# A change to a kernel

A Trainium2 kernel in Tile for eight cores. Each change is traced through the code before it is run; then its result is given, and at the end why.

## The inputs

From the reference program:

~~~python
kernel_name = 'mk_xattn_ffn_d1_seqx_r4_693b3c'
~~~

The reference program's inputs, by name, type and shape, before any split over the cores:

~~~text
x: bfloat16 [8, 512, 256]
ctx_1024: bfloat16 [8, 512, 256]
L0_xattn_Wq: bfloat16 [256, 256]
L0_xattn_Wkv: bfloat16 [256, 512]
L0_xattn_Wout: bfloat16 [256, 256]
L0_xattn_bout: bfloat16 [256]
L0_ffn_q_node_w: bfloat16 [15, 256]
L0_ffn_q_node_b: bfloat16 [15]
L0_ffn_q_w1: bfloat16 [16, 256, 64]
L0_ffn_q_b1: bfloat16 [16, 64]
L0_ffn_q_w2: bfloat16 [16, 64, 256]
L0_ffn_q_b2: bfloat16 [16, 256]
L0_ffn_k_node_w: bfloat16 [15, 256]
L0_ffn_k_node_b: bfloat16 [15]
L0_ffn_k_w1: bfloat16 [16, 256, 64]
L0_ffn_k_b1: bfloat16 [16, 64]
L0_ffn_k_w2: bfloat16 [16, 64, 256]
L0_ffn_k_b2: bfloat16 [16, 256]
L0_ffn_v_node_w: bfloat16 [15, 256]
L0_ffn_v_node_b: bfloat16 [15]
L0_ffn_v_w1: bfloat16 [16, 256, 64]
L0_ffn_v_b1: bfloat16 [16, 64]
L0_ffn_v_w2: bfloat16 [16, 64, 256]
L0_ffn_v_b2: bfloat16 [16, 256]
~~~

## The kernel

This version passes the check below.

~~~python
import numpy as np
import ml_dtypes
from contextlib import ExitStack
from concourse import mybir
import concourse.bass as bass
F32 = mybir.dt.float32
BF = mybir.dt.bfloat16
FP = mybir.dt.float16
I32 = mybir.dt.int32
A = mybir.ActivationFunctionType
O = mybir.AluOpType
AX = mybir.AxisListType
PSUM = bass.MemoryType.PSUM
BIG = float(2.0 ** 100)
SHIFT = 2.0
TREES = ("q", "k", "v")
def input_shard_spec():
    m = ("core_a", "core_b", "hbm")
    return {"x": (m, None, None), "ctx_1024": (m, None, None)}
def _tree_tables():
    mask = np.zeros((48, 3, 8, 128), np.float32)
    sel = np.zeros((48, 48), np.float32)
    for leaf in range(16):
        cur, col = 0, np.zeros(16, np.float32)
        for lev in range(4):
            bit = (leaf >> (3 - lev)) & 1
            col[cur] = 1.0 if bit else -1.0
            col[15] -= 1.0 if bit else 0.0
            cur = 2 * cur + 1 + bit
        for t in range(3):
            c, half = leaf // 2, leaf % 2
            mask[t * 16:t * 16 + 16, t, c, half * 64:half * 64 + 64] = BIG * col[:, None]
            col3 = col.copy()
            col3[15] += 1.0
            sel[t * 16:t * 16 + 16, t * 16 + leaf] = col3
    return mask.reshape(48, -1), sel
def kernel(tc, ins, outs):
    nc = tc.nc
    bf = ml_dtypes.bfloat16
    mask_np, sel_np = _tree_tables()
    idn = np.zeros((128, 129), np.float32)
    idn[:, 0:128] = np.eye(128)
    idn[:, 128] = -1.0 * (np.arange(128) // 16 % 2 == 1)
    mask_d = nc.inline_tensor(mask_np.astype(bf), name="masktab")
    sel_d = nc.inline_tensor(sel_np.astype(bf), name="seltab")
    idn_d = nc.inline_tensor(idn, name="idn")
    idb_d = nc.inline_tensor(np.eye(128, dtype=bf), name="idb")
    idf_d = nc.inline_tensor(np.eye(128, dtype=np.float16), name="idf")
    with ExitStack() as es:
        W = es.enter_context(tc.tile_pool(name="w", bufs=1))
        D = es.enter_context(tc.tile_pool(name="d", bufs=1))
        T = es.enter_context(tc.tile_pool(name="t", bufs=2))
        PP = es.enter_context(tc.tile_pool(name="pp", bufs=4))
        psS = es.enter_context(tc.tile_pool(name="psS", bufs=2, space=PSUM))
        psO = es.enter_context(tc.tile_pool(name="psO", bufs=1, space=PSUM))
        psM = es.enter_context(tc.tile_pool(name="psM", bufs=3, space=PSUM))
        x = D.tile([128, 4, 256], BF, name="x")
        ctx = D.tile([128, 4, 256], BF, name="ctx")
        idb = W.tile([128, 128], BF, name="idb")
        idf = W.tile([128, 128], FP, name="idf")
        ident = W.tile([128, 129], F32, name="ident")
        wq = W.tile([128, 2, 256], BF, name="wq")
        wkv = W.tile([128, 2, 512], BF, name="wkv")
        wo = W.tile([128, 2, 256], BF, name="wo")
        bo = W.tile([128, 256], BF, name="bo")
        nc.sync.dma_start(out=x[:], in_=ins["x"][0].rearrange("(t p) d -> p t d", p=128))
        nc.scalar.dma_start(out=idb[:], in_=idb_d[:, :])
        nc.scalar.dma_start(out=ctx[:], in_=ins["ctx_1024"][0].rearrange("(t p) d -> p t d", p=128))
        nc.sync.dma_start(out=wkv[:], in_=ins["L0_xattn_Wkv"][:, :].rearrange("(p k) n -> p k n", k=2))
        nc.sync.dma_start(out=ident[:], in_=idn_d[:, :])
        nc.scalar.dma_start(out=wq[:], in_=ins["L0_xattn_Wq"][:, :].rearrange("(p k) n -> p k n", k=2))
        nc.sync.dma_start(out=idf[:], in_=idf_d[:, :])
        nc.sync.dma_start(out=wo[:], in_=ins["L0_xattn_Wout"][:, :].rearrange("(p k) n -> p k n", k=2))
        nc.gpsimd.dma_start(out=bo[:], in_=ins["L0_xattn_bout"][:].rearrange("(a n) -> a n", a=1).to_broadcast([128, 256]))
        warm = W.tile([128, 512], BF, name="warm")
        nc.vector.memset(warm[:], 0.0)
        pw = psM.tile([128, 512], F32, name="pm")
        for i in range(6):
            nc.tensor.matmul(pw[:], warm[:, 0:128], warm[:], start=True, stop=True)
        nwt = W.tile([48, 256], BF, name="nwt")
        nb = W.tile([48, 1], BF, name="nb")
        b2 = W.tile([128, 3, 256], BF, name="b2")
        b1 = W.tile([128, 3, 8], BF, name="b1")
        w1s = W.tile([128, 3, 16, 2, 64], BF, name="w1s")
        w1 = W.tile([128, 3, 2, 16, 64], BF, name="w1")
        w2 = W.tile([128, 3, 8, 256], BF, name="w2")
        mask = W.tile([128, 3, 8, 128], BF, name="mask")
        selw = W.tile([128, 48], BF, name="selw")
        wqd = W.tile([128, 2, 16, 2, 16], BF, name="wqd")
        wkd = W.tile([128, 2, 16, 2, 16], BF, name="wkd")
        wk4 = wkv[:, :, 0:256].rearrange("p k (h d) -> p k h d", h=16)
        wq4 = wq[:].rearrange("p k (h d) -> p k h d", h=16)
        for u in range(2):
            for k in range(2):
                nc.gpsimd.tensor_copy(wkd[:, k, :, u, :], wk4[:, k])
        for u in range(2):
            for k in range(2):
                nc.gpsimd.tensor_scalar(wqd[:, k, :, u, :], wq4[:, k], 0.25, 0.0, op0=O.mult, op1=O.add)
        V = D.tile([128, 8, 16, 17], FP, name="V")
        gT = D.tile([128, 4, 128], FP, name="gT")
        selT = D.tile([128, 4, 128], FP, name="selT")
        nc.gpsimd.memset(V[:, :, :, 16:17], 1.0)
        nc.gpsimd.memset(nwt[:], 0.0)
        nc.gpsimd.memset(nb[:], 1.0)
        nc.gpsimd.memset(b2[:], 0.0)
        nc.gpsimd.memset(mask[:].bitcast(I32), 0.0)
        nc.gpsimd.memset(selw[:].bitcast(I32), 0.0)
        nc.gpsimd.memset(gT[:].bitcast(I32), 0.0)
        nc.gpsimd.memset(selT[:].bitcast(I32), 0.0)
        for t, n in enumerate(TREES):
            nc.gpsimd.dma_start(out=nwt[t * 16:t * 16 + 15, :], in_=ins[f"L0_ffn_{n}_node_w"][:, :])
            with nc.allow_non_contiguous_dma(reason="small bias vectors"):
                nc.gpsimd.dma_start(out=nb[t * 16:t * 16 + 15, :], in_=ins[f"L0_ffn_{n}_node_b"][:].rearrange("(n a) -> n a", a=1))
                nc.sync.dma_start(out=b1[:, t, :], in_=ins[f"L0_ffn_{n}_b1"][:, :].rearrange("(c l) h -> (l h) c", l=2))
            nc.gpsimd.dma_start(out=b2[t * 16:t * 16 + 16, t, :], in_=ins[f"L0_ffn_{n}_b2"][:, :])
        nc.sync.dma_start(out=selw[0:48, :], in_=sel_d[:, :])
        nc.sync.dma_start(out=mask[0:48], in_=mask_d[:, :].rearrange("p (t c j) -> p t c j", t=3, c=8))
        for t, n in enumerate(TREES):
            nc.sync.dma_start(out=w1s[:, t], in_=ins[f"L0_ffn_{n}_w1"][:, :, :].rearrange("l (p k) h -> p l k h", k=2))
            nc.sync.dma_start(out=w2[:, t], in_=ins[f"L0_ffn_{n}_w2"][:, :, :].rearrange("(c l) h o -> (l h) c o", l=2))
        nshift = W.tile([128, 1], F32, name="nshift")
        nc.vector.memset(nshift[:], -SHIFT)
        epsc = W.tile([128, 1], F32, name="epsc")
        nc.vector.memset(epsc[:], 1e-5)
        xnT = D.tile([128, 2, 512], FP, name="xnT")
        xnL = D.tile([128, 2, 512], FP, name="xnL")
        ctxT = D.tile([128, 2, 512], BF, name="ctxT")
        qx = D.tile([128, 4, 512], FP, name="qx")
        kT = D.tile([128, 4, 1024], FP, name="kT")
        nwT = W.tile([128, 2, 48], BF, name="nwT")
        st = D.tile([128, 4, 6], F32, name="st")
        mv = D.tile([128, 4, 2], F32, name="mv")
        lv = D.tile([128, 4], F32, name="lv")
        rs = D.tile([128, 4], F32, name="rs")
        for t in range(4):
            nc.vector.bn_stats(st[:, t, :], x[:, t, :])
        for t in range(4):
            nc.vector.bn_aggr(mv[:, t, :], st[:, t, :])
        nc.scalar.activation(lv[:], mv[:, :, 1], A.Ln, bias=epsc[:])
        nc.scalar.activation(rs[:], lv[:], A.Exp, scale=-0.5)
        for t in range(4):
            pt = psM.tile([128, 2, 128], BF, name="pm")
            for k in range(2):
                nc.tensor.transpose(pt[:, k, :], ctx[:, t, k::2], idb[:])
            nc.scalar.copy(ctxT[:, :, t * 128:t * 128 + 128], pt[:])
        xf = D.tile([128, 4, 256], F32, name="xf")
        for t in range(4):
            c = slice(t * 128, t * 128 + 128)
            nc.vector.tensor_scalar(xf[:, t, :], x[:, t, :], mv[:, t, 0:1], rs[:, t:t + 1], op0=O.subtract, op1=O.mult)
            pt = psM.tile([128, 2, 128], F32, name="pm")
            for k in range(2):
                nc.tensor.transpose(pt[:, k, :], xf[:, t, k::2], ident[:, 0:128])
            nc.scalar.copy(xnT[:, :, c], pt[:])
            nc.vector.tensor_tensor(xnL[:, :, c], pt[:], xnT[:, :, c], op=O.subtract)
        def proj_group(g):
            wkg = [wkd[:, k, 4 * g:4 * g + 4].rearrange("p h u d -> p (h u d)") for k in range(2)]
            wqg = [wqd[:, k, 4 * g:4 * g + 4].rearrange("p h u d -> p (h u d)") for k in range(2)]
            ps = psS.tile([128, 2, 512], F32, name="s")
            for k in range(2):
                nc.tensor.matmul(ps[:, 0, :], wkg[k], ctxT[:, k, :], start=(k == 0), stop=(k == 1))
            nc.vector.tensor_copy(kT[:, g, 0:512], ps[:, 0, :])
            for i, (k, src) in enumerate(((0, xnT), (1, xnT), (0, xnL), (1, xnL))):
                nc.tensor.matmul(ps[:, 1, :], wqg[k], src[:, k, :], start=(i == 0), stop=(i == 3))
            qh = T.tile([128, 512], FP, name="qh")
            nc.scalar.copy(qh[:], ps[:, 1, :])
            nc.vector.scalar_tensor_tensor(qx[:, g, :], qh[:], ident[:, 128:129], ps[:, 1, :], op0=O.mult, op1=O.add)
            pk = psM.tile([128, 512], F32, name="pm")
            for k in range(2):
                nc.tensor.matmul(pk[:], wkg[k], xnT[:, k, :], start=(k == 0), stop=(k == 1))
            nc.scalar.copy(kT[:, g, 512:1024], pk[:])
        def proj_v(kb):
            src = ctxT if kb < 4 else xnT
            c0 = (kb % 4) * 128
            ps = psM.tile([128, 256], F32, name="pm")
            for k in range(2):
                nc.tensor.matmul(ps[:], src[:, k, c0:c0 + 128], wkv[:, k, 256:512], start=(k == 0), stop=(k == 1))
            nc.vector.tensor_copy(V[:, kb, :, 0:16], ps[:].rearrange("p (h d) -> p h d", h=16))
        for g in range(4):
            proj_group(g)
            proj_v(2 * g)
            proj_v(2 * g + 1)
        ptn = psM.tile([128, 2, 48], BF, name="pm")
        for k in range(2):
            nc.tensor.transpose(ptn[:, k, :], nwt[:, k::2], idb[0:48, 0:48])
        nc.vector.tensor_copy(nwT[:], ptn[:])
        b1f = W.tile([128, 3, 8], F32, name="b1f")
        nc.gpsimd.tensor_copy(b1f[:], b1[:])
        nbneg = W.tile([48, 1], F32, name="nbneg")
        nc.gpsimd.tensor_scalar(nbneg[:], nb[:], -1.0, 0.0, op0=O.mult, op1=O.add)
        xb = D.tile([128, 4, 256], F32, name="xb")
        for t in range(4):
            nc.gpsimd.tensor_add(xb[:, t], x[:, t], bo[:])
        for t in range(3):
            nc.gpsimd.tensor_copy(w1[:, t].bitcast(I32).rearrange("p k l h -> p l k h"), w1s[:, t].bitcast(I32))
        x1 = D.tile([128, 4, 256], F32, name="x1")
        q2T = D.tile([128, 2, 512], FP, name="q2T")
        k2T = D.tile([128, 2, 512], FP, name="k2T")
        v2 = D.tile([128, 4, 256], FP, name="v2")
        def attn(t):
            po = psO.tile([128, 16, 17], F32, name="po")
            first = [True]
            prev = None
            def av(P, units, jp):
                for u, (g, kb) in enumerate(units):
                    for b in range(2):
                        h = 4 * g + 2 * jp + b
                        nc.tensor.matmul(po[:, h, :], P[:, b, u, :], V[:, kb, h, :], start=first[0], stop=True,
                                         skip_group_check=True)
                        first[0] = False
            for jp in range(2):
                lst = [(g, kb) for g in range(4) for kb in range(5 + t)]
                for f in range(0, len(lst), 4):
                    units = lst[f:f + 4]
                    s = psS.tile([128, 2, 4, 128], F32, name="s")
                    for u, (g, kb) in enumerate(units):
                        for b in range(2):
                            r = 32 * (2 * jp + b)
                            nc.tensor.matmul(s[:, b, u, :], kT[r:r + 32, g, kb * 128:kb * 128 + 128],
                                             qx[r:r + 32, g, t * 128:t * 128 + 128], start=True, stop=True,
                                             skip_group_check=True)
                    P = PP.tile([128, 2, 4, 128], FP, name="P")
                    nc.scalar.activation(P[:], s[:], A.Exp, bias=nshift[:])
                    for u, (g, kb) in enumerate(units):
                        if kb == 4 + t:
                            nc.gpsimd.affine_select(P[:, :, u, :], P[:, :, u, :], pattern=[[0, 2], [1, 128]],
                                                    compare_op=O.is_ge, fill=0.0, base=0, channel_multiplier=-1)
                    if prev is not None:
                        av(*prev)
                    prev = (P, units, jp)
                    yield
            av(*prev)
            rd = T.tile([128, 16], F32, name="rd")
            nc.vector.reciprocal(rd[:], po[:, :, 16])
            o = T.tile([128, 16, 16], F32, name="o")
            nc.vector.tensor_tensor(o[:], po[:, :, 0:16], rd[:].unsqueeze(2).to_broadcast([128, 16, 16]), op=O.mult)
            pt = psM.tile([128, 2, 128], F32, name="pm")
            of = o[:].rearrange("p h d -> p (h d)")
            for k in range(2):
                nc.tensor.transpose(pt[:, k, :], of[:, k::2], ident[:, 0:128])
            oT = T.tile([128, 2, 2, 128], FP, name="oT")
            nc.scalar.copy(oT[:, 0], pt[:])
            nc.vector.tensor_tensor(oT[:, 1], pt[:], oT[:, 0], op=O.subtract)
            ps = psM.tile([128, 256], F32, name="pm")
            for i in range(2):
                for k in range(2):
                    nc.tensor.matmul(ps[:], oT[:, i, k, :], wo[:, k, :], start=(i + k == 0), stop=(i + k == 2))
            nc.vector.tensor_tensor(x1[:, t, :], ps[:], xb[:, t, :], op=O.add)
            yield
        def ffn(t):
            tok = slice(t * 128, t * 128 + 128)
            st2 = T.tile([128, 6], F32, name="st2")
            mv2 = T.tile([128, 2], F32, name="mv2")
            lv2 = T.tile([128, 1], F32, name="lv2")
            rs2 = T.tile([128, 1], F32, name="rs2")
            nc.vector.bn_stats(st2[:], x1[:, t, :])
            nc.vector.bn_aggr(mv2[:], st2[:])
            nc.scalar.activation(lv2[:], mv2[:, 1:2], A.Ln, bias=epsc[:])
            nc.scalar.activation(rs2[:], lv2[:], A.Exp, scale=-0.5)
            xn2 = T.tile([128, 256], F32, name="xn2")
            nc.vector.tensor_scalar(xn2[:], x1[:, t, :], mv2[:, 0:1], rs2[:], op0=O.subtract, op1=O.mult)
            yield
            pt = psM.tile([128, 2, 128], F32, name="pm")
            for k in range(2):
                nc.tensor.transpose(pt[:, k, :], xn2[:, k::2], ident[:, 0:128])
            xT = T.tile([128, 2, 2, 128], FP, name="xT")
            nc.scalar.copy(xT[:, 0], pt[:])
            nc.vector.tensor_tensor(xT[:, 1], pt[:], xT[:, 0], op=O.subtract)
            yield
            ps = psM.tile([48, 128], F32, name="pm")
            for i in range(2):
                for k in range(2):
                    nc.tensor.matmul(ps[:], nwT[:, k, :], xT[:, i, k, :], start=(i + k == 0), stop=(i + k == 2))
            nc.vector.tensor_scalar(gT[0:48, t, :], ps[:], nbneg[:], None, op0=O.is_ge)
            yield
            ps = psM.tile([48, 128], F32, name="pm")
            nc.tensor.matmul(ps[:], selw[:], gT[:, t, :], start=True, stop=True)
            nc.vector.tensor_scalar(selT[0:48, t, :], ps[:], 0.0, None, op0=O.max)
            hids = {}
            def l1(tr):
                hid = T.tile([128, 8, 128], FP, name="hid", bufs=3)
                hids[tr] = hid
                for g in range(2):
                    ph = psM.tile([128, 4, 128], F32, name="pm")
                    for i in range(4):
                        c = 4 * g + i
                        nc.tensor.matmul(ph[:, i, :], mask[:, tr, c, :], gT[:, t, :], start=True, stop=False)
                        for k in range(2):
                            nc.tensor.matmul(ph[:, i, :], w1[:, tr, k, 2 * c:2 * c + 2, :].rearrange("p l h -> p (l h)"),
                                             xT[:, 0, k, :], start=False, stop=(k == 1))
                        if i == 1:
                            yield
                    hb = T.tile([128, 4, 128], FP, name="hb")
                    nc.vector.scalar_tensor_tensor(hb[:], ph[:], -30000.0,
                                                   b1f[:, tr, 4 * g:4 * g + 4].unsqueeze(2).to_broadcast([128, 4, 128]),
                                                   op0=O.max, op1=O.add)
                    nc.vector.tensor_scalar(hid[:, 4 * g:4 * g + 4, :], hb[:], 0.0, None, op0=O.max)
                    yield
            def l2(tr):
                hid = hids[tr]
                if tr < 2:
                    pq = psM.tile([128, 2, 128], F32, name="pm")
                    for oc in range(2):
                        nc.tensor.matmul(pq[:, oc, :], b2[:, tr, oc * 128:oc * 128 + 128], selT[:, t, :], start=True, stop=False)
                        for c in range(8):
                            nc.tensor.matmul(pq[:, oc, :], w2[:, tr, c, oc * 128:oc * 128 + 128], hid[:, c, :],
                                             start=False, stop=(c == 7))
                        yield
                    dst = q2T if tr == 0 else k2T
                    nc.vector.tensor_copy(dst[:, :, tok], pq[:])
                else:
                    pq = psM.tile([128, 256], F32, name="pm")
                    nc.tensor.matmul(pq[:], selT[:, t, :], b2[:, 2, :], start=True, stop=False)
                    for c in range(8):
                        nc.tensor.matmul(pq[:], hid[:, c, :], w2[:, 2, c, :], start=False, stop=(c == 7))
                        if c == 3:
                            yield
                    nc.vector.tensor_copy(v2[:, t, :], pq[:])
                yield
            yield from l1(0)
            yield from l1(1)
            yield from l2(0)
            yield from l1(2)
            yield from l2(1)
            yield from l2(2)
        def step(g, n):
            for _ in range(n):
                if next(g, "end") == "end":
                    return
        NSTEP = 25
        fg, left, owed = None, 0, 0.0
        for t in range(4):
            nfill = 2 * (5 + t) + 1
            for _ in attn(t):
                if fg is not None:
                    owed += NSTEP / nfill
                    step(fg, int(owed))
                    owed -= int(owed)
            if fg is not None:
                for _ in fg:
                    pass
            fg = ffn(t)
        for _ in fg:
            pass
        every = [D.tile([128, 8, 256], BF, name=f"every{t}") for t in range(4)]
        res = [D.tile([128, 256], BF, name=f"res{t}") for t in range(4)]
        with tc.collective(replica_groups=[list(range(8))], shared_outs=[e[:] for e in every], sems=4) as cc:
            for t in range(4):
                s2 = psM.tile([128, 512], F32, name="pm")
                for oc in range(2):
                    nc.tensor.matmul(s2[:], q2T[:, oc, t * 128:t * 128 + 128], k2T[:, oc, :], start=(oc == 0), stop=(oc == 1))
                mx = T.tile([128, 1], F32, name="mx")
                nc.vector.tensor_reduce(mx[:], s2[:], axis=AX.X, op=O.max)
                nm = T.tile([128, 1], F32, name="nm")
                nc.vector.tensor_scalar(nm[:], mx[:], -1.0 / 16, None, op0=O.mult)
                p2 = T.tile([128, 512], FP, name="p2")
                sm = T.tile([128, 1], F32, name="sm")
                nc.scalar.activation(p2[:], s2[:], A.Exp, bias=nm[:], scale=1.0 / 16, accum_out=sm[:])
                rc = T.tile([128, 1], F32, name="rc")
                nc.vector.reciprocal(rc[:], sm[:])
                pt = psS.tile([128, 4, 128], FP, name="s")
                for kb in range(4):
                    nc.tensor.transpose(pt[:, kb, :], p2[:, kb * 128:kb * 128 + 128], idf[:])
                pT = T.tile([128, 4, 128], FP, name="pT")
                nc.scalar.copy(pT[:], pt[:])
                pa = psM.tile([128, 256], F32, name="pm")
                for kb in range(4):
                    nc.tensor.matmul(pa[:], pT[:, kb, :], v2[:, kb, :], start=(kb == 0), stop=(kb == 3))
                nc.vector.scalar_tensor_tensor(res[t][:], pa[:], rc[:], x1[:, t, :], op0=O.mult, op1=O.add)
                cc.remote_dma_broadcast_einops(every[t][:], res[t][:], remote_sem=cc.sems[t], repeat="R p f -> S p R f")
            for t in range(4):
                cc.wait_inc(cc.sems[t], 16, acquire=[every[t][:]])
        for t in range(4):
            eng = nc.sync if t % 2 == 0 else nc.scalar
            eng.dma_start(out=outs[0][:, t * 128:t * 128 + 128, :].rearrange("r p f -> p r f"), in_=every[t][:])
~~~

## The check

Each version is built for the chip and then run in the instruction-level simulator with its race detector on. The run must end, and the outputs must be finite and agree with the reference within bounds. A version can fail by a data race, a semaphore race, a deadlock, NaN or inf, wrong values, a read of memory that it has not written, or a refusal by the build. The simulator fills memory that was never written with NaN and refuses most reads of bytes that still belong to an earlier tile. Tile gives a tile its slot at its first write; tiles of one tag take their slots in the order in which the code first writes them, while other ready work may be reordered; a deadlock over slots is found when the kernel is built.

## Change 1, to the kernel above

~~~diff
--- before.py
+++ after.py
@@ -14,6 +14,7 @@
 BIG = float(2.0 ** 100)
 SHIFT = 2.0
 TREES = ("q", "k", "v")
+ORDER = (1, 0, 2)
 def input_shard_spec():
     m = ("core_a", "core_b", "hbm")
     return {"x": (m, None, None), "ctx_1024": (m, None, None)}
@@ -47,11 +48,12 @@
     idb_d = nc.inline_tensor(np.eye(128, dtype=bf), name="idb")
     idf_d = nc.inline_tensor(np.eye(128, dtype=np.float16), name="idf")
     with ExitStack() as es:
+        es.enter_context(tc.manual_schedule())
         W = es.enter_context(tc.tile_pool(name="w", bufs=1))
         D = es.enter_context(tc.tile_pool(name="d", bufs=1))
         T = es.enter_context(tc.tile_pool(name="t", bufs=2))
         PP = es.enter_context(tc.tile_pool(name="pp", bufs=4))
-        psS = es.enter_context(tc.tile_pool(name="psS", bufs=2, space=PSUM))
+        psS = es.enter_context(tc.tile_pool(name="psS", bufs=1, space=PSUM))
         psO = es.enter_context(tc.tile_pool(name="psO", bufs=1, space=PSUM))
         psM = es.enter_context(tc.tile_pool(name="psM", bufs=3, space=PSUM))
         x = D.tile([128, 4, 256], BF, name="x")
@@ -63,24 +65,10 @@
         wkv = W.tile([128, 2, 512], BF, name="wkv")
         wo = W.tile([128, 2, 256], BF, name="wo")
         bo = W.tile([128, 256], BF, name="bo")
-        nc.sync.dma_start(out=x[:], in_=ins["x"][0].rearrange("(t p) d -> p t d", p=128))
-        nc.scalar.dma_start(out=idb[:], in_=idb_d[:, :])
-        nc.scalar.dma_start(out=ctx[:], in_=ins["ctx_1024"][0].rearrange("(t p) d -> p t d", p=128))
-        nc.sync.dma_start(out=wkv[:], in_=ins["L0_xattn_Wkv"][:, :].rearrange("(p k) n -> p k n", k=2))
-        nc.sync.dma_start(out=ident[:], in_=idn_d[:, :])
-        nc.scalar.dma_start(out=wq[:], in_=ins["L0_xattn_Wq"][:, :].rearrange("(p k) n -> p k n", k=2))
-        nc.sync.dma_start(out=idf[:], in_=idf_d[:, :])
-        nc.sync.dma_start(out=wo[:], in_=ins["L0_xattn_Wout"][:, :].rearrange("(p k) n -> p k n", k=2))
-        nc.gpsimd.dma_start(out=bo[:], in_=ins["L0_xattn_bout"][:].rearrange("(a n) -> a n", a=1).to_broadcast([128, 256]))
-        warm = W.tile([128, 512], BF, name="warm")
-        nc.vector.memset(warm[:], 0.0)
-        pw = psM.tile([128, 512], F32, name="pm")
-        for i in range(6):
-            nc.tensor.matmul(pw[:], warm[:, 0:128], warm[:], start=True, stop=True)
         nwt = W.tile([48, 256], BF, name="nwt")
         nb = W.tile([48, 1], BF, name="nb")
+        b1r = W.tile([24, 128], BF, name="b1r")
         b2 = W.tile([128, 3, 256], BF, name="b2")
-        b1 = W.tile([128, 3, 8], BF, name="b1")
         w1s = W.tile([128, 3, 16, 2, 64], BF, name="w1s")
         w1 = W.tile([128, 3, 2, 16, 64], BF, name="w1")
         w2 = W.tile([128, 3, 8, 256], BF, name="w2")
@@ -88,40 +76,49 @@
         selw = W.tile([128, 48], BF, name="selw")
         wqd = W.tile([128, 2, 16, 2, 16], BF, name="wqd")
         wkd = W.tile([128, 2, 16, 2, 16], BF, name="wkd")
-        wk4 = wkv[:, :, 0:256].rearrange("p k (h d) -> p k h d", h=16)
-        wq4 = wq[:].rearrange("p k (h d) -> p k h d", h=16)
-        for u in range(2):
-            for k in range(2):
-                nc.gpsimd.tensor_copy(wkd[:, k, :, u, :], wk4[:, k])
-        for u in range(2):
-            for k in range(2):
-                nc.gpsimd.tensor_scalar(wqd[:, k, :, u, :], wq4[:, k], 0.25, 0.0, op0=O.mult, op1=O.add)
         V = D.tile([128, 8, 16, 17], FP, name="V")
         gT = D.tile([128, 4, 128], FP, name="gT")
         selT = D.tile([128, 4, 128], FP, name="selT")
-        nc.gpsimd.memset(V[:, :, :, 16:17], 1.0)
+        warm = W.tile([128, 512], BF, name="warm")
+        nshift = W.tile([128, 1], F32, name="nshift")
+        zz = W.tile([128, 1], F32, name="zz")
+        nc.gpsimd.memset(warm[:], 0.0)
         nc.gpsimd.memset(nwt[:], 0.0)
         nc.gpsimd.memset(nb[:], 1.0)
-        nc.gpsimd.memset(b2[:], 0.0)
+        nc.sync.dma_start(out=ctx[:], in_=ins["ctx_1024"][0].rearrange("(t p) d -> p t d", p=128))
+        nc.scalar.dma_start(out=idb[:], in_=idb_d[:, :])
+        nc.sync.dma_start(out=x[:], in_=ins["x"][0].rearrange("(t p) d -> p t d", p=128))
+        nc.scalar.dma_start(out=wkv[:], in_=ins["L0_xattn_Wkv"][:, :].rearrange("(p k) n -> p k n", k=2))
+        nc.sync.dma_start(out=ident[:], in_=idn_d[:, :])
+        nc.scalar.dma_start(out=wq[:], in_=ins["L0_xattn_Wq"][:, :].rearrange("(p k) n -> p k n", k=2))
+        nc.sync.dma_start(out=wo[:], in_=ins["L0_xattn_Wout"][:, :].rearrange("(p k) n -> p k n", k=2))
+        nc.sync.dma_start(out=bo[:], in_=ins["L0_xattn_bout"][:].rearrange("(a n) -> a n", a=1).to_broadcast([128, 256]))
+        nc.vector.memset(nshift[:], -SHIFT)
+        nc.vector.memset(zz[:], 0.0)
+        nc.scalar.activation(zz[:], zz[:], A.Exp)
+        nc.gpsimd.memset(V[:, :, :, 16:17], 1.0)
+        nc.gpsimd.memset(b2[:].bitcast(I32), 0.0)
         nc.gpsimd.memset(mask[:].bitcast(I32), 0.0)
         nc.gpsimd.memset(selw[:].bitcast(I32), 0.0)
         nc.gpsimd.memset(gT[:].bitcast(I32), 0.0)
         nc.gpsimd.memset(selT[:].bitcast(I32), 0.0)
         for t, n in enumerate(TREES):
-            nc.gpsimd.dma_start(out=nwt[t * 16:t * 16 + 15, :], in_=ins[f"L0_ffn_{n}_node_w"][:, :])
-            with nc.allow_non_contiguous_dma(reason="small bias vectors"):
-                nc.gpsimd.dma_start(out=nb[t * 16:t * 16 + 15, :], in_=ins[f"L0_ffn_{n}_node_b"][:].rearrange("(n a) -> n a", a=1))
-                nc.sync.dma_start(out=b1[:, t, :], in_=ins[f"L0_ffn_{n}_b1"][:, :].rearrange("(c l) h -> (l h) c", l=2))
-            nc.gpsimd.dma_start(out=b2[t * 16:t * 16 + 16, t, :], in_=ins[f"L0_ffn_{n}_b2"][:, :])
+            nc.sync.dma_start(out=nwt[t * 16:t * 16 + 15, :], in_=ins[f"L0_ffn_{n}_node_w"][:, :])
         nc.sync.dma_start(out=selw[0:48, :], in_=sel_d[:, :])
         nc.sync.dma_start(out=mask[0:48], in_=mask_d[:, :].rearrange("p (t c j) -> p t c j", t=3, c=8))
         for t, n in enumerate(TREES):
+            nc.sync.dma_start(out=b1r[t * 8:t * 8 + 8, :], in_=ins[f"L0_ffn_{n}_b1"][:, :].rearrange("(c l) h -> c (l h)", l=2))
+            with nc.allow_non_contiguous_dma(reason="small bias vectors"):
+                nc.sync.dma_start(out=nb[t * 16:t * 16 + 15, :], in_=ins[f"L0_ffn_{n}_node_b"][:].rearrange("(n a) -> n a", a=1))
+            nc.sync.dma_start(out=b2[t * 16:t * 16 + 16, t, :], in_=ins[f"L0_ffn_{n}_b2"][:, :])
+        for t in ORDER:
+            n = TREES[t]
             nc.sync.dma_start(out=w1s[:, t], in_=ins[f"L0_ffn_{n}_w1"][:, :, :].rearrange("l (p k) h -> p l k h", k=2))
             nc.sync.dma_start(out=w2[:, t], in_=ins[f"L0_ffn_{n}_w2"][:, :, :].rearrange("(c l) h o -> (l h) c o", l=2))
-        nshift = W.tile([128, 1], F32, name="nshift")
-        nc.vector.memset(nshift[:], -SHIFT)
-        epsc = W.tile([128, 1], F32, name="epsc")
-        nc.vector.memset(epsc[:], 1e-5)
+        nc.sync.dma_start(out=idf[:], in_=idf_d[:, :])
+        pw = psO.tile([128, 512], F32, name="po")
+        for i in range(6):
+            nc.tensor.matmul(pw[:], warm[:, 0:128], warm[:], start=True, stop=True)
         xnT = D.tile([128, 2, 512], FP, name="xnT")
         xnL = D.tile([128, 2, 512], FP, name="xnL")
         ctxT = D.tile([128, 2, 512], BF, name="ctxT")
@@ -130,132 +127,133 @@
         nwT = W.tile([128, 2, 48], BF, name="nwT")
         st = D.tile([128, 4, 6], F32, name="st")
         mv = D.tile([128, 4, 2], F32, name="mv")
-        lv = D.tile([128, 4], F32, name="lv")
         rs = D.tile([128, 4], F32, name="rs")
-        for t in range(4):
-            nc.vector.bn_stats(st[:, t, :], x[:, t, :])
-        for t in range(4):
-            nc.vector.bn_aggr(mv[:, t, :], st[:, t, :])
-        nc.scalar.activation(lv[:], mv[:, :, 1], A.Ln, bias=epsc[:])
-        nc.scalar.activation(rs[:], lv[:], A.Exp, scale=-0.5)
+        xf = D.tile([128, 4, 256], F32, name="xf")
+        xb = D.tile([128, 4, 256], F32, name="xb")
+        b1f = W.tile([128, 24], F32, name="b1f")
+        nbneg = W.tile([48, 1], F32, name="nbneg")
+        wk4 = wkv[:, :, 0:256].rearrange("p k (h d) -> p k h d", h=16)
+        wq4 = wq[:].rearrange("p k (h d) -> p k h d", h=16)
         for t in range(4):
             pt = psM.tile([128, 2, 128], BF, name="pm")
             for k in range(2):
                 nc.tensor.transpose(pt[:, k, :], ctx[:, t, k::2], idb[:])
             nc.scalar.copy(ctxT[:, :, t * 128:t * 128 + 128], pt[:])
-        xf = D.tile([128, 4, 256], F32, name="xf")
-        for t in range(4):
-            c = slice(t * 128, t * 128 + 128)
+        for t in range(4):
+            nc.vector.bn_stats(st[:, t, :], x[:, t, :])
+        for u in range(2):
+            for k in range(2):
+                nc.vector.tensor_copy(wkd[:, k, :, u, :], wk4[:, k])
+        for t in range(4):
+            nc.vector.bn_aggr(mv[:, t, :], st[:, t, :])
+        nc.gpsimd.tensor_scalar(rs[:], mv[:, :, 1], 1e-5, -0.5, op0=O.add, op1=O.pow)
+        for t in range(4):
             nc.vector.tensor_scalar(xf[:, t, :], x[:, t, :], mv[:, t, 0:1], rs[:, t:t + 1], op0=O.subtract, op1=O.mult)
-            pt = psM.tile([128, 2, 128], F32, name="pm")
-            for k in range(2):
-                nc.tensor.transpose(pt[:, k, :], xf[:, t, k::2], ident[:, 0:128])
-            nc.scalar.copy(xnT[:, :, c], pt[:])
-            nc.vector.tensor_tensor(xnL[:, :, c], pt[:], xnT[:, :, c], op=O.subtract)
-        def proj_group(g):
-            wkg = [wkd[:, k, 4 * g:4 * g + 4].rearrange("p h u d -> p (h u d)") for k in range(2)]
-            wqg = [wqd[:, k, 4 * g:4 * g + 4].rearrange("p h u d -> p (h u d)") for k in range(2)]
-            ps = psS.tile([128, 2, 512], F32, name="s")
-            for k in range(2):
-                nc.tensor.matmul(ps[:, 0, :], wkg[k], ctxT[:, k, :], start=(k == 0), stop=(k == 1))
-            nc.vector.tensor_copy(kT[:, g, 0:512], ps[:, 0, :])
-            for i, (k, src) in enumerate(((0, xnT), (1, xnT), (0, xnL), (1, xnL))):
-                nc.tensor.matmul(ps[:, 1, :], wqg[k], src[:, k, :], start=(i == 0), stop=(i == 3))
-            qh = T.tile([128, 512], FP, name="qh")
-            nc.scalar.copy(qh[:], ps[:, 1, :])
-            nc.vector.scalar_tensor_tensor(qx[:, g, :], qh[:], ident[:, 128:129], ps[:, 1, :], op0=O.mult, op1=O.add)
-            pk = psM.tile([128, 512], F32, name="pm")
-            for k in range(2):
-                nc.tensor.matmul(pk[:], wkg[k], xnT[:, k, :], start=(k == 0), stop=(k == 1))
-            nc.scalar.copy(kT[:, g, 512:1024], pk[:])
-        def proj_v(kb):
+        for u in range(2):
+            for k in range(2):
+                nc.vector.tensor_scalar(wqd[:, k, :, u, :], wq4[:, k], 0.25, None, op0=O.mult)
+        wkg = [[wkd[:, k, 4 * g:4 * g + 4].rearrange("p h u d -> p (h u d)") for k in range(2)] for g in range(4)]
+        wqg = [[wqd[:, k, 4 * g:4 * g + 4].rearrange("p h u d -> p (h u d)") for k in range(2)] for g in range(4)]
+        sp = psS.tile([128, 4, 512], F32, name="s")
+        for g in range(4):
+            for k in range(2):
+                nc.tensor.matmul(sp[:, g, :], wkg[g][k], ctxT[:, k, :], start=(k == 0), stop=(k == 1))
+            nc.scalar.copy(kT[:, g, 0:512], sp[:, g, :])
+        def proj_v(kb, eng):
             src = ctxT if kb < 4 else xnT
             c0 = (kb % 4) * 128
             ps = psM.tile([128, 256], F32, name="pm")
             for k in range(2):
                 nc.tensor.matmul(ps[:], src[:, k, c0:c0 + 128], wkv[:, k, 256:512], start=(k == 0), stop=(k == 1))
-            nc.vector.tensor_copy(V[:, kb, :, 0:16], ps[:].rearrange("p (h d) -> p h d", h=16))
-        for g in range(4):
-            proj_group(g)
-            proj_v(2 * g)
-            proj_v(2 * g + 1)
-        ptn = psM.tile([128, 2, 48], BF, name="pm")
-        for k in range(2):
-            nc.tensor.transpose(ptn[:, k, :], nwt[:, k::2], idb[0:48, 0:48])
-        nc.vector.tensor_copy(nwT[:], ptn[:])
-        b1f = W.tile([128, 3, 8], F32, name="b1f")
-        nc.gpsimd.tensor_copy(b1f[:], b1[:])
-        nbneg = W.tile([48, 1], F32, name="nbneg")
-        nc.gpsimd.tensor_scalar(nbneg[:], nb[:], -1.0, 0.0, op0=O.mult, op1=O.add)
-        xb = D.tile([128, 4, 256], F32, name="xb")
+            if eng == "act":
+                nc.scalar.copy(V[:, kb, :, 0:16], ps[:].rearrange("p (h d) -> p h d", h=16))
+            else:
+                nc.vector.tensor_copy(V[:, kb, :, 0:16], ps[:].rearrange("p (h d) -> p h d", h=16))
+        for t in range(4):
+            c = slice(t * 128, t * 128 + 128)
+            pt = psM.tile([128, 2, 128], F32, name="pm")
+            for k in range(2):
+                nc.tensor.transpose(pt[:, k, :], xf[:, t, k::2], ident[:, 0:128])
+            nc.vector.tensor_copy(xnT[:, :, c], pt[:])
+            nc.vector.tensor_tensor(xnL[:, :, c], pt[:], xnT[:, :, c], op=O.subtract)
+        def proj_q(g):
+            ps = psM.tile([128, 512], F32, name="pm")
+            for i, (k, src) in enumerate(((0, xnT), (1, xnT), (0, xnL), (1, xnL))):
+                nc.tensor.matmul(ps[:], wqg[g][k], src[:, k, :], start=(i == 0), stop=(i == 3))
+            qh = T.tile([128, 512], FP, name="qh")
+            nc.scalar.copy(qh[:], ps[:])
+            nc.vector.scalar_tensor_tensor(qx[:, g, :], qh[:], ident[:, 128:129], ps[:], op0=O.mult, op1=O.add)
+        def proj_k(g):
+            pk = psM.tile([128, 512], F32, name="pm")
+            for k in range(2):
+                nc.tensor.matmul(pk[:], wkg[g][k], xnT[:, k, :], start=(k == 0), stop=(k == 1))
+            nc.vector.tensor_copy(kT[:, g, 512:1024], pk[:])
+        def small_weights():
+            ptn = psM.tile([128, 2, 48], BF, name="pm")
+            for k in range(2):
+                nc.tensor.transpose(ptn[:, k, :], nwt[:, k::2], idb[0:48, 0:48])
+            nc.vector.tensor_copy(nwT[:], ptn[:])
+            ptb = psM.tile([128, 24], BF, name="pm")
+            nc.tensor.transpose(ptb[:], b1r[:], idb[0:24, 0:24])
+            nc.vector.tensor_copy(b1f[:], ptb[:])
+            nc.vector.tensor_scalar(nbneg[:], nb[:], -1.0, None, op0=O.mult)
         for t in range(4):
             nc.gpsimd.tensor_add(xb[:, t], x[:, t], bo[:])
-        for t in range(3):
-            nc.gpsimd.tensor_copy(w1[:, t].bitcast(I32).rearrange("p k l h -> p l k h"), w1s[:, t].bitcast(I32))
         x1 = D.tile([128, 4, 256], F32, name="x1")
         q2T = D.tile([128, 2, 512], FP, name="q2T")
         k2T = D.tile([128, 2, 512], FP, name="k2T")
         v2 = D.tile([128, 4, 256], FP, name="v2")
-        def attn(t):
-            po = psO.tile([128, 16, 17], F32, name="po")
-            first = [True]
-            prev = None
-            def av(P, units, jp):
-                for u, (g, kb) in enumerate(units):
-                    for b in range(2):
-                        h = 4 * g + 2 * jp + b
-                        nc.tensor.matmul(po[:, h, :], P[:, b, u, :], V[:, kb, h, :], start=first[0], stop=True,
-                                         skip_group_check=True)
-                        first[0] = False
-            for jp in range(2):
-                lst = [(g, kb) for g in range(4) for kb in range(5 + t)]
-                for f in range(0, len(lst), 4):
-                    units = lst[f:f + 4]
-                    s = psS.tile([128, 2, 4, 128], F32, name="s")
-                    for u, (g, kb) in enumerate(units):
-                        for b in range(2):
-                            r = 32 * (2 * jp + b)
-                            nc.tensor.matmul(s[:, b, u, :], kT[r:r + 32, g, kb * 128:kb * 128 + 128],
-                                             qx[r:r + 32, g, t * 128:t * 128 + 128], start=True, stop=True,
-                                             skip_group_check=True)
-                    P = PP.tile([128, 2, 4, 128], FP, name="P")
-                    nc.scalar.activation(P[:], s[:], A.Exp, bias=nshift[:])
-                    for u, (g, kb) in enumerate(units):
-                        if kb == 4 + t:
-                            nc.gpsimd.affine_select(P[:, :, u, :], P[:, :, u, :], pattern=[[0, 2], [1, 128]],
-                                                    compare_op=O.is_ge, fill=0.0, base=0, channel_multiplier=-1)
-                    if prev is not None:
-                        av(*prev)
-                    prev = (P, units, jp)
-                    yield
-            av(*prev)
+        class Fill:
+            pass
+        def s_fill(t, units, w):
+            f = Fill()
+            f.units = units
+            s = psS.tile([128, 4, 4, 128], F32, name="s")
+            for u, (g, kb) in enumerate(units):
+                for j in range(4):
+                    r = 32 * j
+                    nc.tensor.matmul(s[:, j, u, :], kT[r:r + 32, g, kb * 128:kb * 128 + 128],
+                                     qx[r:r + 32, g, t * 128:t * 128 + 128], start=True, stop=True,
+                                     skip_group_check=True)
+            f.P = PP.tile([128, 4, 4, 128], FP, name="P")
+            nc.scalar.activation(f.P[:], s[:], A.Exp, bias=nshift[:])
+            if units[0][1] == 4 + t:
+                for j in range(4):
+                    nc.gpsimd.affine_select(f.P[:, j], f.P[:, j], pattern=[[0, 4], [1, 128]],
+                                            compare_op=O.is_ge, fill=0.0, base=0, channel_multiplier=-1)
+            return f
+        def av(po, f, first):
+            for u, (g, kb) in enumerate(f.units):
+                for j in range(4):
+                    h = 4 * g + j
+                    nc.tensor.matmul(po[:, h, :], f.P[:, j, u, :], V[:, kb, h, :], start=(first and u + j == 0), stop=True,
+                                     skip_group_check=True)
+        xTs = {}
+        def chain(t, po):
             rd = T.tile([128, 16], F32, name="rd")
             nc.vector.reciprocal(rd[:], po[:, :, 16])
             o = T.tile([128, 16, 16], F32, name="o")
             nc.vector.tensor_tensor(o[:], po[:, :, 0:16], rd[:].unsqueeze(2).to_broadcast([128, 16, 16]), op=O.mult)
+            yield
             pt = psM.tile([128, 2, 128], F32, name="pm")
             of = o[:].rearrange("p h d -> p (h d)")
             for k in range(2):
                 nc.tensor.transpose(pt[:, k, :], of[:, k::2], ident[:, 0:128])
             oT = T.tile([128, 2, 2, 128], FP, name="oT")
-            nc.scalar.copy(oT[:, 0], pt[:])
+            nc.vector.tensor_copy(oT[:, 0], pt[:])
             nc.vector.tensor_tensor(oT[:, 1], pt[:], oT[:, 0], op=O.subtract)
+            yield
             ps = psM.tile([128, 256], F32, name="pm")
             for i in range(2):
                 for k in range(2):
                     nc.tensor.matmul(ps[:], oT[:, i, k, :], wo[:, k, :], start=(i + k == 0), stop=(i + k == 2))
             nc.vector.tensor_tensor(x1[:, t, :], ps[:], xb[:, t, :], op=O.add)
-            yield
-        def ffn(t):
-            tok = slice(t * 128, t * 128 + 128)
             st2 = T.tile([128, 6], F32, name="st2")
             mv2 = T.tile([128, 2], F32, name="mv2")
-            lv2 = T.tile([128, 1], F32, name="lv2")
             rs2 = T.tile([128, 1], F32, name="rs2")
             nc.vector.bn_stats(st2[:], x1[:, t, :])
             nc.vector.bn_aggr(mv2[:], st2[:])
-            nc.scalar.activation(lv2[:], mv2[:, 1:2], A.Ln, bias=epsc[:])
-            nc.scalar.activation(rs2[:], lv2[:], A.Exp, scale=-0.5)
+            nc.gpsimd.tensor_scalar(rs2[:], mv2[:, 1:2], 1e-5, -0.5, op0=O.add, op1=O.pow)
             xn2 = T.tile([128, 256], F32, name="xn2")
             nc.vector.tensor_scalar(xn2[:], x1[:, t, :], mv2[:, 0:1], rs2[:], op0=O.subtract, op1=O.mult)
             yield
@@ -263,8 +261,9 @@
             for k in range(2):
                 nc.tensor.transpose(pt[:, k, :], xn2[:, k::2], ident[:, 0:128])
             xT = T.tile([128, 2, 2, 128], FP, name="xT")
-            nc.scalar.copy(xT[:, 0], pt[:])
+            nc.vector.tensor_copy(xT[:, 0], pt[:])
             nc.vector.tensor_tensor(xT[:, 1], pt[:], xT[:, 0], op=O.subtract)
+            xTs[t] = xT
             yield
             ps = psM.tile([48, 128], F32, name="pm")
             for i in range(2):
@@ -275,6 +274,9 @@
             ps = psM.tile([48, 128], F32, name="pm")
             nc.tensor.matmul(ps[:], selw[:], gT[:, t, :], start=True, stop=True)
             nc.vector.tensor_scalar(selT[0:48, t, :], ps[:], 0.0, None, op0=O.max)
+        def ffn(t, order, act_share=False):
+            tok = slice(t * 128, t * 128 + 128)
+            xT = xTs[t]
             hids = {}
             def l1(tr):
                 hid = T.tile([128, 8, 128], FP, name="hid", bufs=3)
@@ -289,11 +291,16 @@
                                              xT[:, 0, k, :], start=False, stop=(k == 1))
                         if i == 1:
                             yield
-                    hb = T.tile([128, 4, 128], FP, name="hb")
-                    nc.vector.scalar_tensor_tensor(hb[:], ph[:], -30000.0,
-                                                   b1f[:, tr, 4 * g:4 * g + 4].unsqueeze(2).to_broadcast([128, 4, 128]),
-                                                   op0=O.max, op1=O.add)
-                    nc.vector.tensor_scalar(hid[:, 4 * g:4 * g + 4, :], hb[:], 0.0, None, op0=O.max)
+                    if act_share and g == 1:
+                        for i in range(4):
+                            c = 4 * g + i
+                            nc.scalar.activation(hid[:, c, :], ph[:, i, :], A.Relu, bias=b1f[:, 8 * tr + c:8 * tr + c + 1])
+                    else:
+                        hb = T.tile([128, 4, 128], FP, name="hb")
+                        nc.vector.scalar_tensor_tensor(hb[:], ph[:], -30000.0,
+                                                       b1f[:, 8 * tr + 4 * g:8 * tr + 4 * g + 4].unsqueeze(2).to_broadcast([128, 4, 128]),
+                                                       op0=O.max, op1=O.add)
+                        nc.vector.tensor_scalar(hid[:, 4 * g:4 * g + 4, :], hb[:], 0.0, None, op0=O.max)
                     yield
             def l2(tr):
                 hid = hids[tr]
@@ -304,7 +311,8 @@
                         for c in range(8):
                             nc.tensor.matmul(pq[:, oc, :], w2[:, tr, c, oc * 128:oc * 128 + 128], hid[:, c, :],
                                              start=False, stop=(c == 7))
-                        yield
+                        if oc == 0:
+                            yield
                     dst = q2T if tr == 0 else k2T
                     nc.vector.tensor_copy(dst[:, :, tok], pq[:])
                 else:
@@ -316,31 +324,80 @@
                             yield
                     nc.vector.tensor_copy(v2[:, t, :], pq[:])
                 yield
-            yield from l1(0)
-            yield from l1(1)
-            yield from l2(0)
-            yield from l1(2)
-            yield from l2(1)
-            yield from l2(2)
-        def step(g, n):
-            for _ in range(n):
-                if next(g, "end") == "end":
-                    return
-        NSTEP = 25
-        fg, left, owed = None, 0, 0.0
-        for t in range(4):
-            nfill = 2 * (5 + t) + 1
-            for _ in attn(t):
-                if fg is not None:
-                    owed += NSTEP / nfill
-                    step(fg, int(owed))
-                    owed -= int(owed)
-            if fg is not None:
-                for _ in fg:
-                    pass
-            fg = ffn(t)
-        for _ in fg:
-            pass
+            a, b, c = order
+            yield from l1(a)
+            yield from l1(b)
+            yield from l2(a)
+            yield from l1(c)
+            yield from l2(b)
+            yield from l2(c)
+        from collections import deque
+        heavy = deque()
+        HN = 18
+        def run_heavy(n):
+            while n > 0 and heavy:
+                if next(heavy[0], "end") == "end":
+                    heavy.popleft()
+                else:
+                    n -= 1
+        proj_q(0)
+        proj_v(0, "act")
+        proj_v(1, "act")
+        extra0 = [
+            [lambda: proj_k(0), lambda: proj_q(1), lambda: proj_v(2, "dve"), lambda: proj_v(3, "dve")],
+            [lambda: proj_k(1), lambda: proj_q(2), lambda: proj_v(4, "dve")],
+            [lambda: proj_k(2), lambda: proj_q(3), lambda: proj_v(5, "dve")],
+            [lambda: proj_k(3), lambda: proj_v(6, "dve"), small_weights],
+            [lambda: proj_v(7, "dve")],
+        ]
+        chains = None
+        for t in range(4):
+            if t == 0:
+                fills = [[(g, kb) for kb in range(4)] for g in range(4)] + [[(g, 4) for g in range(4)]]
+            else:
+                fills = [[(g, 4 + t) for g in range(4)]] + [[(g, kb) for g in range(4)] for kb in range(4 + t)]
+            po = None
+            pend = deque()
+            nav = 0
+            for i, units in enumerate(fills):
+                pend.append((i, s_fill(t, units, i)))
+                if t == 0:
+                    for fn in extra0[i]:
+                        fn()
+                if chains is not None:
+                    if next(chains, "end") == "end":
+                        chains = None
+                lag = 1
+                if len(pend) > lag:
+                    if t > 0 and pend[0][0] == 0 and i < 3:
+                        todo = [pend[1]] if len(pend) > 2 else []
+                    else:
+                        todo = [pend[0]]
+                    for it in todo:
+                        if po is None:
+                            po = psO.tile([128, 16, 17], F32, name="po")
+                        av(po, it[1], nav == 0)
+                        nav += 1
+                        pend.remove(it)
+                run_heavy(2)
+                if chains is not None:
+                    if next(chains, "end") == "end":
+                        chains = None
+                run_heavy(1)
+                if t > 0 and i == 2:
+                    heavy.append(ffn(t - 1, ORDER))
+            for it in list(pend):
+                av(po, it[1], nav == 0)
+                nav += 1
+            chains = chain(t, po)
+            if t == 0:
+                for tt in ORDER:
+                    nc.gpsimd.tensor_copy(w1[:, tt].bitcast(I32).rearrange("p k l h -> p l k h"), w1s[:, tt].bitcast(I32))
+        for _ in chains:
+            run_heavy(2)
+        run_heavy(100)
+        heavy.append(ffn(3, ORDER, act_share=True))
+        run_heavy(100)
         every = [D.tile([128, 8, 256], BF, name=f"every{t}") for t in range(4)]
         res = [D.tile([128, 256], BF, name=f"res{t}") for t in range(4)]
         with tc.collective(replica_groups=[list(range(8))], shared_outs=[e[:] for e in every], sems=4) as cc:
~~~

### Trace

1. Inventory.
   - Header: `ORDER` is added.
   - Pools: `tc.manual_schedule()` is entered; `psS` drops to one slot.
   - Loads: reordered, mostly onto sync. `b1` becomes `b1r` [24,128]; `warm` and `zz` are set up early; `pw` moves to tag `po`; `epsc` and `lv` go.
   - Norms: Ln/Exp becomes `O.pow` on gpsimd. `wkd`/`wqd` move to vector.
   - Projections: `sp` [128,4,512] in tag `s`; `proj_q`, `proj_k` and `small_weights` use `pm`.
   - Attention: fills of four units by four heads, `P` [128,4,4,128], a deferred `av`, and `chain` split from `ffn`.
   - FFN: tree order 1,0,2; `act_share` uses Relu on ACT; the driver uses deques.

2. PSUM space. `s` is now 4*512*4 = 8192 B, four banks in one slot. `po` is one bank, `pm` three. The sum is 8 banks, exactly the capacity the Trainium skill gives. `P` doubles to 4096 B by four slots, 8 KiB more; listed SBUF tiles stay far below the limit. The later `pt` [128,4,128] FP in tag `s` fits its slot.

3. Row tiles. Does `s[:, j, u, :]` let two row tiles write one bank, which the PSUM page of the Trainium skill warns of? `j` strides 2048 B, so bank j receives only row group `r = 32*j`. Each `start=True` clears bits, not data, and each score is one matmul. ACT reads all four banks in one Exp after those writes, and the next fill waits for it on the sole slot. Closed.

4. First trips at t=0. Fill 0 is g=0, kb 0..3, needing `kT[:,0,0:512]` (copied from `sp`) and `qx[:,0]` (from `proj_q(0)`). Fill 1 needs `qx[:,1]`: `proj_q(1)` is in `extra0[0]`. Fills 2 and 3 get theirs from `extra0[1]` and `extra0[2]`. Fill 4 is (g,4) and needs `kT[:,g,512:640]` for all g; `proj_k(3)` is in `extra0[3]`, before it. V: `av` of fill 0 runs at i=1 and needs kb 0..3, written before the loop and in `extra0[0]`. Fill 4's `av` needs kb 4, from `extra0[1]`. kb 5, 6, 7 are all written within t=0. No read precedes its writer.

5. Fills at t>0. For t=1 there are 6: kb=5, then 0..4. At i=1 `pend` is [0,1] and `todo` is empty; at i=2 fill 1 goes; at i=3 fill 0; at i=4 fill 2; the rest after the loop. Every fill is consumed once. `units[0][1] == 4 + t` selects fill 0 here and fill 4 at t=0, exactly the diagonal; every unit in it has that kb, so the pattern `[[0, 4], [1, 128]]` on `f.P[:, j]` is right.

6. `P` slots. Could fill 4 need the slot of `P` 0 before its reader is issued? Its `av` is at i=3. Fill 4 and fill 5 can take the slots of fills 1 and 0, read at i=2 and i=3; fill 6 can take that of fill 2, read at i=4. No held slot blocks its own reader.

7. `po`, one slot. `pw` is only written, by matmuls without later users. For t=1, `po` is created at i=2, while `chain(0)` segment 1, its last reader, runs at i=0. In issue order the reader comes first. The first `av` carries `start` only on u=j=0; later heads find clear bits and overwrite, then add, within one 1088 B region. At t>0 fill 1 is first and `nav == 0` follows it. Closed.

8. Chain against FFN. `chain` has five yields, so six `next` calls end it: two each at i=0,1,2. The kept `yield` after the `gT` write counts among them. `ffn(t-1)` is appended at i==2 after the last `next`, so `xTs`, `gT` and `selT` are written. An FFN has 3*4 + 2+2+2 = 18 yields. Started at t=1 i=3, it gets 9 steps there and 9 at t=2 i=0..2. `ffn(1)` gets 12 and then 6, finished at t=3 i=1. `ffn(2)` gets 15 and is drained by `run_heavy`.

9. `xT` with two slots: `xT`(2) is first written at t=3 i=1 and needs slot 0, whose last reader in `ffn(0)` was issued at t=2. `xT`(3) is written after the loop and needs slot 1; `ffn(1)` is done. `hid` has three slots and FFNs run one after another.

10. `pm` with three slots under fixed order. A heavy tile can stay open across a yield (`ph` at i==1, `pq`). Between two heavy resumptions at most one chain segment runs, and each segment makes at most one `pm` tile, consumed within it. So at most two of three are unreleased at a request. No cycle.

11. Queue order. sync waits for Pool memsets of `nwt`, `selw`, `mask`, `nb`, `b2`; Pool's memsets precede its first wait, `rs`, which needs `mv` from vector and `x` from sync, loaded before those waits. Pool's `xb` needs `bo`, also early. The `w1` copies wait for `w1s` at the end of sync, which nothing later on Pool feeds. No loop.

12. Operands. `b1r` rows 8t..8t+7 are all written by three DMAs; its transpose gives `b1f[(l h), 8*tr + c]`, and both FFN reads use that index. `ptb` is BF with 24 columns, even and contiguous. `rs` reads SBUF only, so gpsimd is allowed as to memory; the Trainium skill does not say whether it has pow. Mathematically (var+1e-5)^-0.5 equals the old pair. `nbneg` and `wqd` use a lone mult with None, a form already present. `epsc` and `lv` have no remaining reader.

13. Relu on ACT. `act_share` takes per-chunk bias `b1f[:, 8*tr + c]`. Unselected leaves hold about -2^100 or lower, so Relu gives 0; selected ones give max(ph+b,0), as vector does. There is no fp16 intermediate to overflow, so omitting the -30000 clamp is safe.

14. `w1` copies are issued after t=0's fills, before `ffn(0)` at t=1 i=3. `idf` arrives last on sync and its readers are in the collective. The collective's lines are unchanged; how manual order affects its internals is not printed.

15. Weighing. No fault was found. The riskiest new access is the single `po` slot reused under fixed order, closed by `chains` being advanced at i=0 before the first `av` at i=2. Residual doubt rests on `O.pow` on gpsimd and on the manual schedule. The forecast is a pass.

Verdict before the run: it passes the check (chance of passing: 80 in 100).

### Result

The version was refused by the build.

~~~text
AssertionError: tensor_scalar on nc.gpsimd: op0=add and op1=pow must each be one of bypass, add, subtract, mult, max, min, is_equal, is_gt, is_ge, is_le, is_lt, the Pool engine's TENSOR_SCALAR op set (neuron-cc: NCC_IXCG966 "Instruction engine check failed (Pool)"; a bit-vector op pair is a Vector-engine-only form there, NCC_IBIR766). not_equal and the bit-vector ops run on nc.vector.tensor_scalar; divide, pow, mod and abs_max on neither engine's tensor_scalar
~~~

## Trying a fix

The message refuses a `tensor_scalar` on `nc.gpsimd` with `op0=add` and `op1=pow`: `add` is in Pool's set, `pow` is not, and the vector form lacks it too. Steps 12 and 15 left `O.pow` as a doubt. The change replaced each `A.Ln` and `A.Exp` pair by such a call, for `rs` from `mv[:, :, 1]` and, inside `chain`, for `rs2` from `mv2[:, 1:2]`. The call for `rs` is built first; the one for `rs2` is the same slip. A repair has to supply (var + 1e-5) to the power -0.5 from allowed operations. Moving the call to vector would be refused as well, so both places take back Ln with bias `epsc` and Exp with scale -0.5 on `nc.scalar`, with `epsc`, `lv` and `lv2` declared again. The order, pools and chains of the change stay.

~~~diff
--- before.py
+++ after.py
@@ -96,4 +96,6 @@
         nc.vector.memset(nshift[:], -SHIFT)
         nc.vector.memset(zz[:], 0.0)
+        epsc = W.tile([128, 1], F32, name="epsc")
+        nc.vector.memset(epsc[:], 1e-5)
         nc.scalar.activation(zz[:], zz[:], A.Exp)
         nc.gpsimd.memset(V[:, :, :, 16:17], 1.0)
@@ -147,5 +149,7 @@
         for t in range(4):
             nc.vector.bn_aggr(mv[:, t, :], st[:, t, :])
-        nc.gpsimd.tensor_scalar(rs[:], mv[:, :, 1], 1e-5, -0.5, op0=O.add, op1=O.pow)
+        lv = D.tile([128, 4], F32, name="lv")
+        nc.scalar.activation(lv[:], mv[:, :, 1], A.Ln, bias=epsc[:])
+        nc.scalar.activation(rs[:], lv[:], A.Exp, scale=-0.5)
         for t in range(4):
             nc.vector.tensor_scalar(xf[:, t, :], x[:, t, :], mv[:, t, 0:1], rs[:, t:t + 1], op0=O.subtract, op1=O.mult)
@@ -254,5 +258,7 @@
             nc.vector.bn_stats(st2[:], x1[:, t, :])
             nc.vector.bn_aggr(mv2[:], st2[:])
-            nc.gpsimd.tensor_scalar(rs2[:], mv2[:, 1:2], 1e-5, -0.5, op0=O.add, op1=O.pow)
+            lv2 = T.tile([128, 1], F32, name="lv2")
+            nc.scalar.activation(lv2[:], mv2[:, 1:2], A.Ln, bias=epsc[:])
+            nc.scalar.activation(rs2[:], lv2[:], A.Exp, scale=-0.5)
             xn2 = T.tile([128, 256], F32, name="xn2")
             nc.vector.tensor_scalar(xn2[:], x1[:, t, :], mv2[:, 0:1], rs2[:], op0=O.subtract, op1=O.mult)
~~~

Both `pow` calls are gone, and the restored pairs are forms that the passing kernel built. In the fixed ACT order each Ln waits only for vector work written before it, whose matmuls depend on earlier Exps, so no wait loops back. `epsc`, `lv` and two `lv2` slots add a few bytes per partition and no PSUM. The remaining risk is a fault that the refusal hid, in the manual schedule, the slots or the collective; it weighs moderately. Chance of passing: 80 in 100.

The patched version passed the check.

The run confirms that the Ln and Exp pairs replace both refused calls under the manual schedule, though the patched version was not run on a chip. It cures the fault and gives up keeping the inverse root off ACT. No run tested either place alone. The forecast's "whose matmuls depend on earlier Exps" fails for `rs`: its Ln reads what `bn_stats` and `bn_aggr` make from `x`, and no matmul feeds them.

## Why change 1 failed

Each op of a `tensor_scalar` is checked against the op set of the engine that the call names. The rule comes from the message, which also excludes the op on the vector form. Data, shapes, order and memory play no part. Before the change these lines were safe because the inverse root was made by two ACT functions, and the Pool `tensor_scalar` calls used only `O.mult` and `O.add`.

On a chip. The build refuses this version, so no program exists and nothing reaches a chip.

The trace in hindsight. Step 12 stopped short. It reached the right op and left open whether gpsimd has it, and step 15 turned that into residual doubt under a forecast of a pass. SBUF operands settle memory access only; each op of a `tensor_scalar` needs its own check against the engine's op set. The diff showed that the two `pow` lines were new forms. The printed code does not list Pool's set, so the exact refusal needed the tool's rule.

Step 5 has a slip that plays no part in the refusal. For t=1 it puts "the rest after the loop" once fill 2 is consumed, but at i=5 `pend` is [3,4,5] and `todo` is `[pend[0]]`, so fill 3 is consumed inside the loop and only fills 4 and 5 after it. Every fill is still consumed once. The counts of step 8 hold: `chain` has five yields, after `o`, after `oT`, after `xn2`, after `xTs[t] = xT` and after the `gT` write, and the 9 steps of `ffn(0)` at t=1 come from i=3 to 5. The patched version passed, so the refusal hid no second fault that the check finds.

To carry over. When a change moves an inverse square root into a `tensor_scalar` with `O.pow`, check that op against the op set of that instruction on that engine. Per this message, neither Pool's nor Vector's `tensor_scalar` has pow, while Ln followed by Exp with scale -0.5 on ACT builds and passes.
